# A change to a kernel

A Trainium2 kernel in Tile. Each change is traced through the code before it is run; then its result is given, and at the end why.

## The inputs

The reference program's inputs, by name, type and shape:

~~~text
L0_attn_x: float32 [8, 1024, 256]
L0_attn_Wq: float32 [256, 256]
L0_attn_bq: float32 [256]
L0_attn_Wk: float32 [256, 256]
L0_attn_bk: float32 [256]
L0_attn_Wv: float32 [256, 256]
L0_attn_bv: float32 [256]
L0_attn_Wo: float32 [256, 256]
L0_attn_bo: float32 [256]
L0_ffn_w_freq_real: float32 [256, 256]
L0_ffn_w_freq_imag: float32 [256, 256]
L0_ffn_bias: float32 [256]
L1_attn_W_kqv: float32 [256, 768]
L1_attn_m: float32 [16, 1, 1]
L1_ffn_ln1_weight: float32 [256]
L1_ffn_ln1_bias: float32 [256]
L1_ffn_ln2_weight: float32 [256]
L1_ffn_ln2_bias: float32 [256]
L1_ffn_qkv_weight: float32 [512, 256]
L1_ffn_proj_weight: float32 [256, 256]
L1_ffn_router_weight: float32 [256, 8]
L1_ffn_moe_w1: float32 [8, 256, 1024]
L1_ffn_moe_w2: float32 [8, 1024, 256]
~~~

## The kernel

This version passes the check below. Parts that the changes do not touch are left out, as marked.

~~~python
from contextlib import ExitStack
import concourse.bass as bass
import concourse.tile as tile
from concourse import mybir
from concourse.masks import make_identity
from concourse._compat import with_exitstack
F32 = mybir.dt.float32
I32 = mybir.dt.int32
AF = mybir.ActivationFunctionType
ALU = mybir.AluOpType
AX = mybir.AxisListType
PSUM = bass.MemoryType.PSUM
DRAM = bass.MemoryType.DRAM
P = 128
EPS = 1e-5
NEG = -1e9
MASKED = -1e30
@with_exitstack
def kernel_body(
    ctx: ExitStack,
    tc: tile.TileContext,
    x: bass.AP,
# ... lines 23 to 36 left out
    ln1w: bass.AP,
# ... lines 38 to 47 left out
):
    nc = tc.nc
    N, S, D = x.shape
    H = m1.shape[1]
    HD = D // H
    E, _, F = w1.shape
    NB = S // P
    NT = N * NB
    CAP = -(-(N * S * 2 * 5) // (E * 4))
    GS = 512 if CAP % 512 == 0 else P
    SH = min(S, 512)
    TG = min(NB, 4)
    NHG = H // 4
    ctx.enter_context(nc.allow_non_contiguous_dma(reason="small parameter layouts"))
    const = ctx.enter_context(tc.tile_pool(name="const", bufs=1))
    xpool = ctx.enter_context(tc.tile_pool(name="xres", bufs=1))
    ps_big = ctx.enter_context(tc.tile_pool(name="ps_big", bufs=2, space=PSUM))
    ps_s = ctx.enter_context(tc.tile_pool(name="ps_s", bufs=2, space=PSUM))
    ps_pv = ctx.enter_context(tc.tile_pool(name="ps_pv", bufs=1, space=PSUM))
    dram = ctx.enter_context(tc.tile_pool(name="dram", bufs=1, space=DRAM))
    small = ctx.enter_context(tc.tile_pool(name="small", bufs=4))
    def big(name):
        return ps_big.tile([P, 1024], F32, tag="big", name=name)
    def quarter(name):
        return ps_s.tile([P, 512], F32, tag="s", name=name)
    xt = []
    for n in range(N):
        t = xpool.tile([P, NB, D], F32, tag=f"x{n}", name=f"x{n}")
        nc.sync.dma_start(out=t, in_=x[n].rearrange("(j p) d -> p j d", p=P))
        xt.append(t)
    def load_w(ap, name, width, pool=const):
        t = pool.tile([P, 2, width], F32, tag=name, name=name)
        nc.scalar.dma_start(out=t, in_=ap.rearrange("(c p) f -> p c f", p=P))
        return t
    def load_col(ap, name, pool=const):
        t = pool.tile([P, 2], F32, tag=name, name=name)
        nc.gpsimd.dma_start(out=t, in_=ap.rearrange("(c p) -> p c", p=P))
        return t
    def load_row(ap, name, width, pool=const):
        t = pool.tile([P, width], F32, tag=name, name=name)
        nc.gpsimd.dma_start(out=t, in_=ap.partition_broadcast(P))
        return t
    first = ExitStack()
    early = first.enter_context(tc.tile_pool(name="early", bufs=1))
# ... lines 92 to 95 left out
    wqk_s = early.tile([P, 2, 2, 512], F32, tag="wqk_s", name="wqk_s")
    nc.scalar.dma_start(out=wqk_s, in_=wqk1.rearrange("(c p) t f -> p c t f", p=P))
    wv1_s = load_w(wv1, "wv1_s", 512, early)
# ... lines 99 to 103 left out
    m_r = load_row(m1[0], "m_r", H, early)
    wqkv_s = load_w(wqkv, "wqkv_s", 512)
    wproj_s = load_w(wproj, "wproj_s", D)
# ... lines 107 to 111 left out
    ident = const.tile([P, P], F32, tag="ident", name="ident")
    make_identity(nc, ident)
    mhalf = const.tile([P, max(N, NB)], F32, tag="mhalf", name="mhalf")
    nc.gpsimd.memset(mhalf, -0.5)
    rel = early.tile([P, S], F32, tag="rel", name="rel")
    nc.gpsimd.iota(
        rel,
        pattern=[[1, S]],
        base=-(S - P),
        channel_multiplier=-1,
        allow_small_or_imprecise_dtypes=True,
    )
    cmask = early.tile([P, P], F32, tag="cmask", name="cmask")
    nc.gpsimd.memset(cmask, 0.0)
    nc.gpsimd.affine_select(
        out=cmask,
        in_=cmask,
        pattern=[[-1, P]],
        compare_op=ALU.is_ge,
        fill=MASKED,
        base=0,
        channel_multiplier=1,
    )
    xg = dram.tile([E * CAP, D], F32, tag="xg", name="xg")
    yb = dram.tile([E * CAP, D], F32, tag="yb", name="yb")
    zero = const.tile([P, D], F32, tag="zero", name="zero")
# ... lines 138 to 144 left out
    def evacuate(dst, src):
        state["flip"] ^= 1
        if state["flip"]:
            nc.vector.tensor_copy(out=dst, in_=src)
        else:
            nc.scalar.copy(out=dst, in_=src)
    def evacuate_affine(dst, src, w, b):
        state["flip"] ^= 1
        if state["flip"]:
            nc.vector.tensor_scalar(
                out=dst, in0=src, scalar1=w, scalar2=b, op0=ALU.mult, op1=ALU.add
            )
        else:
            nc.scalar.activation(dst, src, AF.Identity, bias=b, scale=w)
    def transpose_blocks(dst, src, nblk, name, affine=None):
        for c in range(2):
            for j0 in range(0, nblk, 4):
                jn = min(4, nblk - j0)
                pt = quarter(f"{name}_{c}_{j0}")
                for j in range(jn):
                    nc.tensor.transpose(
                        pt[:, j * P : (j + 1) * P],
                        src[:, j0 + j, c * P : (c + 1) * P],
                        ident,
                    )
                d = dst[:, c, j0 * P : (j0 + jn) * P]
                if affine is None:
                    evacuate(d, pt[:, : jn * P])
                else:
                    w, b = affine
                    evacuate_affine(d, pt[:, : jn * P], w[:, c : c + 1], b[:, c : c + 1])
    def layernorm(outs, ins, name):
        g = len(ins)
        st = small.tile([P, g, 6], F32, tag="ln_st", name=f"{name}_st", padded_shape=[P, 8, 6])
        mv = small.tile([P, g, 2], F32, tag="ln_mv", name=f"{name}_mv", padded_shape=[P, 8, 2])
        rs = small.tile([P, g], F32, tag="ln_rs", name=f"{name}_rs", padded_shape=[P, 8])
        for i in range(g):
            nc.vector.bn_stats(out=st[:, i, :], in_=ins[i])
            nc.vector.bn_aggr(out=mv[:, i, :], in_=st[:, i, :])
        nc.gpsimd.tensor_scalar(
            out=rs, in0=mv[:, :, 1], scalar1=EPS, scalar2=None, op0=ALU.add
        )
        nc.gpsimd.tensor_tensor(out=rs, in0=rs, in1=mhalf[:, :g], op=ALU.pow)
        for i in range(g):
            nc.vector.tensor_scalar(
                out=outs[i],
                in0=ins[i],
                scalar1=mv[:, i, 0:1],
                scalar2=rs[:, i : i + 1],
                op0=ALU.subtract,
                op1=ALU.mult,
            )
    def token_matmul(ps, lhs_t, j0, jn, rhs, width=D):
        for j in range(jn):
            for c in range(2):
                nc.tensor.matmul(
                    ps[:, j * width : (j + 1) * width],
                    lhsT=lhs_t[:, c, (j0 + j) * P : (j0 + j + 1) * P],
                    rhs=rhs[:, c, :],
                    start=(c == 0),
                    stop=(c == 1),
                )
    def feature_matmul(ps, rhs_t, w, o0):
        for s0 in range(0, S, SH):
            for c in range(2):
                nc.tensor.matmul(
                    ps[:, s0 : s0 + SH],
                    lhsT=w[:, c, o0 : o0 + P],
                    rhs=rhs_t[:, c, s0 : s0 + SH],
                    start=(c == 0),
                    stop=(c == 1),
                )
    weff = early.tile([P, 2, D], F32, tag="weff", name="weff")
    with tc.tile_pool(name="dftp", bufs=1) as dp:
        trig = dp.tile([P, 3, 2, D], F32, tag="trig", name="trig")
        nc.scalar.dma_start(out=trig, in_=dft.rearrange("t (c p) f -> p t c f", p=P))
        wri = dp.tile([P, 2, 2, D], F32, tag="wri", name="wri")
        nc.scalar.dma_start(out=wri[:, 0], in_=wfr.rearrange("(c p) f -> p c f", p=P))
        nc.scalar.dma_start(out=wri[:, 1], in_=wfi.rearrange("(c p) f -> p c f", p=P))
        ab = dp.tile([P, 2, 2, D], F32, tag="ab", name="ab")
# ... lines 225 to 253 left out
    with (
        tc.tile_pool(name="xT", bufs=2) as xtp,
        tc.tile_pool(name="rows", bufs=7) as rows,
        tc.tile_pool(name="qkv1", bufs=1) as qkvp,
        tc.tile_pool(name="pT", bufs=4) as ptp,
        tc.tile_pool(name="stat", bufs=3) as stat,
    ):
        def row(name):
            return rows.tile([P, 1024], F32, tag="row", name=name)[:, :S]
        def elu(ps, bias, name):
            z = row(f"{name}_z")
            nc.scalar.activation(z, ps[:, :S], AF.Identity, bias=bias)
            e = row(f"{name}_e")
            nc.vector.tensor_scalar(out=e, in0=z, scalar1=0.0, scalar2=None, op0=ALU.min)
            nc.scalar.activation(e, e, AF.Exp)
            nc.vector.scalar_tensor_tensor(
                out=z, in0=e, scalar=-1.0, in1=z, op0=ALU.add, op1=ALU.max
            )
            return z
        for n in range(N):
            xn = xt[n]
            blocks = [xn[:, j, :] for j in range(NB)]
            xT = xtp.tile([P, 2, S], F32, tag="xT", name=f"xTa{n}")
            transpose_blocks(xT, xn, NB, f"ta{n}")
            vT = xtp.tile([P, 2, S], F32, tag="xT", name=f"vT{n}")
            for hc in range(2):
                sums = stat.tile([P, 2], F32, tag="sums", name=f"sums{n}_{hc}")
# ... lines 281 to 293 left out
                ps = big(f"v{n}_{hc}")
# ... lines 295 to 304 left out
                ps = big(f"q{n}_{hc}")
# ... lines 306 to 326 left out
            for j0 in range(0, NB, TG):
                ps = big(f"o{n}_{j0}")
                token_matmul(ps, vT, j0, TG, wo_s)
                g = rows.tile([P, 1024], F32, tag="row", name=f"g{n}_{j0}")
# ... lines 331 to 341 left out
            layernorm(blocks, blocks, f"lna{n}")
            xT = xtp.tile([P, 2, S], F32, tag="xT", name=f"xTb{n}")
            transpose_blocks(xT, xn, NB, f"tb{n}")
            for j0 in range(0, NB, TG):
                ps = big(f"f{n}_{j0}")
                token_matmul(ps, xT, j0, TG, weff)
                g = rows.tile([P, 1024], F32, tag="row", name=f"fg{n}_{j0}")
# ... lines 349 to 358 left out
            layernorm(blocks, blocks, f"lnb{n}")
            xT = xtp.tile([P, 2, S], F32, tag="xT", name=f"xTc{n}")
            transpose_blocks(xT, xn, NB, f"tc{n}")
            qk = qkvp.tile([P, 2, NHG, S], F32, tag="qk", name=f"qk{n}")
            for t in range(2):
                for g in range(NHG):
# ... lines 365 to 374 left out
                    if t == 0:
                        nc.scalar.mul(out=qk[:, t, g, :], in_=ps[:, :S], mul=1.0 / D**0.5)
                    else:
                        nc.vector.tensor_copy(out=qk[:, t, g, :], in_=ps[:, :S])
            vv = qkvp.tile([P, NB, 512], F32, tag="vv", name=f"vv{n}")
            for j0 in range(0, NB, 2):
                ps = big(f"vv{n}_{j0}")
                token_matmul(ps, xT, j0, 2, wv1_s, 512)
                evacuate(vv[:, j0 : j0 + 2, :].rearrange("p j d -> p (j d)"), ps)
            units = [(h, i) for h in range(H) for i in range(NB)]
            bias, stats, sums4, outs, probs, probs_t = {}, {}, {}, {}, {}, {}
            def scores(h, i):
                g, r0 = h // 4, 32 * (h % 4)
                if i == 0:
                    rb = row(f"rb{n}_{h}")
                    nc.gpsimd.tensor_scalar(
                        out=rb,
                        in0=rel,
                        scalar1=m_r[:, h : h + 1],
                        scalar2=1.0,
                        op0=ALU.mult,
                        op1=ALU.mult,
                    )
                    nc.gpsimd.tensor_tensor(
                        out=rb[:, S - P :], in0=rb[:, S - P :], in1=cmask, op=ALU.add
                    )
                    bias[h] = rb
                    stats[h] = stat.tile([P, NB], F32, tag="nmax", name=f"nmax{n}_{h}")
                    if h % 4 == 0:
                        sums4[g] = stat.tile([P, 4, NB], F32, tag="rsum", name=f"rsum{n}_{g}")
                rb, nmax, rsum = bias[h], stats[h], sums4[g][:, h % 4, :]
                nk = (i + 1) * P
                ps = big(f"s{n}_{h}_{i}")
                for k0 in range(0, nk, 512):
                    kn = min(512, nk - k0)
                    nc.tensor.matmul(
                        ps[:, k0 : k0 + kn],
                        lhsT=qk[r0 : r0 + 32, 0, g, i * P : (i + 1) * P],
                        rhs=qk[r0 : r0 + 32, 1, g, k0 : k0 + kn],
                        start=True,
                        stop=True,
                    )
                t = rows.tile([P, 1024], F32, tag="row", name=f"t{n}_{h}_{i}")
                nc.vector.tensor_tensor_reduce(
                    out=t[:, :nk],
                    in0=ps[:, :nk],
                    in1=rb[:, S - nk :],
                    scale=-1.0,
                    scalar=3.0e38,
                    op0=ALU.add,
                    op1=ALU.min,
                    accum_out=nmax[:, i : i + 1],
                )
                nc.scalar.activation(
                    t[:, :nk],
                    t[:, :nk],
                    AF.Exp,
                    bias=nmax[:, i : i + 1],
                    scale=-1.0,
                    accum_out=rsum[:, i : i + 1],
                )
                probs[h, i] = t
            def transposed(h, i):
                t = probs.pop((h, i))
                probs_t[h, i] = []
                for k0 in range(0, i + 1, 4):
                    kn = min(4, i + 1 - k0)
                    pt = quarter(f"pt{n}_{h}_{i}_{k0}")
                    for k in range(kn):
                        nc.tensor.transpose(
                            pt[:, k * P : (k + 1) * P],
                            t[:, (k0 + k) * P : (k0 + k + 1) * P],
                            ident,
                        )
                    pT = ptp.tile([P, 512], F32, tag="pT", name=f"pT{n}_{h}_{i}_{k0}")
                    evacuate(pT[:, : kn * P], pt[:, : kn * P])
                    probs_t[h, i] += [pT[:, k * P : (k + 1) * P] for k in range(kn)]
            def products(h, i):
                g, r0 = h // 4, 32 * (h % 4)
                if r0 == 0 and i == 0:
                    outs[g] = ps_pv.tile([P, 1024], F32, tag="pv", name=f"pv{n}_{g}")
                pv = outs[g]
                for k, pT in enumerate(probs_t.pop((h, i))):
                    nc.tensor.matmul(
                        pv[r0 : r0 + 32, i * P : (i + 1) * P],
                        lhsT=vv[:, k, h * 32 : (h + 1) * 32],
                        rhs=pT,
                        start=(k == 0),
                        stop=(k == i),
                    )
                if r0 < 96 or i < NB - 1:
                    return
                rsum = sums4[g]
                nc.vector.reciprocal(out=rsum, in_=rsum)
                o = row(f"ov{n}_{g}")
                evacuate(o, pv[:, :S])
                for i0 in range(0, NB, TG):
                    po = quarter(f"po{n}_{g}_{i0}")
                    for k in range(TG):
                        nc.tensor.transpose(
                            po[:, k * P : (k + 1) * P], o[:, (i0 + k) * P : (i0 + k + 1) * P], ident
                        )
                    ah = stat.tile([P, TG, 4, HD], F32, tag="ah", name=f"ah{n}_{g}_{i0}")
                    nc.vector.tensor_tensor(
                        out=ah,
                        in0=po[:, : TG * P].rearrange("p (i h d) -> p i h d", h=4, d=32)[
                            :, :, :, :HD
                        ],
                        in1=rsum[:, :, i0 : i0 + TG]
                        .rearrange("p h i -> p i h")
                        .unsqueeze(3)
                        .to_broadcast([P, TG, 4, HD]),
                        op=ALU.mult,
                    )
                    xh = xn[:, i0 : i0 + TG, g * 4 * HD : (g + 1) * 4 * HD]
                    nc.gpsimd.tensor_tensor(
                        out=xh, in0=xh, in1=ah.rearrange("p i h d -> p i (h d)"), op=ALU.add
                    )
            for step in range(len(units) + 3):
                if step < len(units):
                    scores(*units[step])
                if 0 <= step - 2 < len(units):
                    transposed(*units[step - 2])
                if step >= 3:
                    products(*units[step - 3])
            layernorm(blocks, blocks, f"lnc{n}")
    first.close()
    logits = const.tile([P, N, NB, E], F32, tag="logits", name="logits")
    route = ctx.enter_context(tc.tile_pool(name="route", bufs=1))
    idx_put = route.tile([P, 2, NT], I32, tag="idx_put", name="idx_put")
    idx_get = route.tile([P, 2, NT], I32, tag="idx_get", name="idx_get")
    wts = route.tile([P, 2, NT], F32, tag="wts", name="wts")
    with ExitStack() as disp:
        xmp = disp.enter_context(tc.tile_pool(name="xm", bufs=1))
        xm = [
            xmp.tile([P, N, D], F32, tag=f"xm{j}", name=f"xm{j}") for j in range(NB)
        ]
        with (
            tc.tile_pool(name="lT", bufs=2) as ltp,
            tc.tile_pool(name="qd", bufs=2) as qdp,
            tc.tile_pool(name="prod", bufs=2) as prp,
            tc.tile_pool(name="sc", bufs=1) as scp,
        ):
            QH = 4
            for j in range(NB):
                here = [xt[n][:, j, :] for n in range(N)]
                mine = [xm[j][:, n, :] for n in range(N)]
                layernorm(mine, here, f"ln1_{j}")
                lT = ltp.tile([P, 2, N * P], F32, tag="lT", name=f"l1T{j}")
                transpose_blocks(lT, xm[j], N, f"td{j}", affine=(ln1w_c, ln1b_c))
                qq = qdp.tile([P, N, D], F32, tag="qa", name=f"qq{j}")
                kv = qdp.tile([P, N, D], F32, tag="kv", name=f"kv{j}")
# ... lines 527 to 540 left out
                def by_kv(a):
                    return a.rearrange("p s (g r d) -> p s g r d", r=2, d=HD)
                kv4 = kv.rearrange("p s (t g d) -> p s t g d", t=2, d=HD)
                keys, values = kv4[:, :, 0], kv4[:, :, 1]
                sc = scp.tile([P, N, N, H], F32, tag="sc", name=f"sc{j}")
                nc.gpsimd.memset(sc, NEG * HD**0.5)
                for b in range(N):
                    for s0 in range(b, N, QH):
                        sn = min(QH, N - s0)
                        pr = prp.tile([P, QH, D], F32, tag="pr", name=f"pr{j}_{b}_{s0}")
# ... lines 551 to 564 left out
                mx = scp.tile([P, N * H], F32, tag="mx", name=f"mx{j}")
# ... lines 566 to 585 left out
                acc = qdp.tile([P, N, D], F32, tag="qa", name=f"acc{j}")
                for b in range(N):
                    for s0 in range(b, N, QH):
# ... lines 589 to 591 left out
                        else:
                            pr = prp.tile([P, QH, D], F32, tag="pr", name=f"pa{j}_{b}_{s0}")
# ... lines 594 to 611 left out
                aT = ltp.tile([P, 2, N * P], F32, tag="lT", name=f"aT{j}")
# ... lines 613 to 629 left out
                rT = ltp.tile([P, 2, N * P], F32, tag="lT", name=f"rT{j}")
# ... lines 631 to 645 left out
        with tc.tile_pool(name="rt", bufs=1) as rt:
            def te(name):
                return rt.tile([P, NT, E], F32, tag=name, name=name)
            def t1(name):
                return rt.tile([P, NT], F32, tag=name, name=name)
            def bc(a):
                return a.unsqueeze(2).to_broadcast([P, NT, E])
# ... lines 653 to 660 left out
            before = rt.tile([P, P], F32, tag="before", name="before")
# ... lines 662 to 671 left out
            ones = rt.tile([P, P], F32, tag="ones", name="ones")
            nc.gpsimd.memset(ones, 1.0)
            ones_t = rt.tile([P, NT], F32, tag="ones_t", name="ones_t")
# ... lines 675 to 784 left out
    FC = F // P
    GB = GS // P
    with (
        tc.tile_pool(name="we", bufs=2) as we,
        tc.tile_pool(name="xe", bufs=3) as xe,
        tc.tile_pool(name="he", bufs=2) as he,
    ):
        for e in range(E):
            w1_s = we.tile([P, 2, F], F32, tag="w1_s", name=f"w1_{e}")
            nc.scalar.dma_start(out=w1_s, in_=w1[e].rearrange("(c p) f -> p c f", p=P))
            w2_s = we.tile([P, FC, D], F32, tag="w2_s", name=f"w2_{e}")
            nc.scalar.dma_start(out=w2_s, in_=w2[e].rearrange("(c p) d -> p c d", p=P))
            for g0 in range(e * CAP, (e + 1) * CAP, GS):
                xin = xe.tile([P, GB, D], F32, tag="xin", name=f"xin{g0}")
# ... lines 799 to 801 left out
                xeT = he.tile([P, 2, GS], F32, tag="xeT", name=f"xeT{g0}")
                transpose_blocks(xeT, xin, GB, f"tg{g0}", affine=(ln2w_c, ln2b_c))
                hT = he.tile([P, FC, GS], F32, tag="hT", name=f"hT{g0}")
# ... lines 805 to 815 left out
                yo = xe.tile([P, GB, D], F32, tag="yo", name=f"yo{g0}")
# ... lines 817 to 832 left out
    with tc.tile_pool(name="yg", bufs=8) as yg:
        for n in range(N):
            blocks = [xt[n][:, j, :] for j in range(NB)]
            for j in range(NB):
                for k in range(2):
                    tt = n * NB + j
                    y = yg.tile([P, D], F32, tag="y", name=f"yk{tt}_{k}")
# ... lines 840 to 848 left out
                    nc.vector.scalar_tensor_tensor(
                        out=blocks[j],
                        in0=y,
                        scalar=wts[:, k, tt : tt + 1],
                        in1=blocks[j],
# ... lines 854 to 856 left out
            layernorm(blocks, blocks, f"lnd{n}")
            nc.sync.dma_start(out=out[n].rearrange("(j p) d -> p j d", p=P), in_=xt[n])
def _laid_out(inputs):
    import numpy as np
    g = {k: np.ascontiguousarray(v) for k, v in inputs.items()}
    D = g["L0_attn_Wq"].shape[0]
    H = g["L1_attn_m"].shape[0]
    HD = D // H
    kqv = g["L1_attn_W_kqv"]
    heads = np.zeros((D, 3, H, 32), kqv.dtype)
    heads[..., :HD] = kqv.reshape(D, 3, H, HD)
    qkv = g["L1_ffn_qkv_weight"].reshape(H // 2, 4, HD, D)
    qkv = np.concatenate(
        [qkv[:, :2].reshape(-1, D), qkv[:, 2].reshape(-1, D), qkv[:, 3].reshape(-1, D)]
    )
    angle = np.outer(np.arange(D), np.arange(D)) % D * (2 * np.pi / D)
    dft = np.stack([np.cos(angle), np.sin(angle), -np.sin(angle)]) / D**0.5
    return {
        "x": g["L0_attn_x"],
        "wq0": g["L0_attn_Wq"],
        "bq0": g["L0_attn_bq"],
        "wk0": g["L0_attn_Wk"],
        "bk0": g["L0_attn_bk"],
        "wv0": g["L0_attn_Wv"],
        "bv0": g["L0_attn_bv"],
        "wo0": g["L0_attn_Wo"],
        "bo0": g["L0_attn_bo"],
        "wfr": g["L0_ffn_w_freq_real"],
        "wfi": g["L0_ffn_w_freq_imag"],
        "fbias": g["L0_ffn_bias"],
        "wqk1": np.ascontiguousarray(heads[:, [1, 0]]).reshape(D, 2, H * 32),
        "wv1": np.ascontiguousarray(heads[:, 2]).reshape(D, H * 32),
        "m1": g["L1_attn_m"].reshape(1, H),
        "ln1w": g["L1_ffn_ln1_weight"],
        "ln1b": g["L1_ffn_ln1_bias"],
        "ln2w": g["L1_ffn_ln2_weight"],
        "ln2b": g["L1_ffn_ln2_bias"],
        "wqkv": np.ascontiguousarray(qkv.T),
        "wproj": np.ascontiguousarray(g["L1_ffn_proj_weight"].T),
        "wrout": g["L1_ffn_router_weight"],
        "w1": g["L1_ffn_moe_w1"],
        "w2": g["L1_ffn_moe_w2"],
        "dft": dft.astype(np.float32),
    }
def kernel(**inputs):
# ... lines 902 to 904 left out
    arrays, args = {}, {}
    for name, a in _laid_out(inputs).items():
        arrays[f"in_{name}"] = a
        args[name] = nc.dram_tensor(
            f"in_{name}", a.shape, mybir.dt.from_np(a.dtype), kind="ExternalInput"
        ).ap()
    out = nc.dram_tensor("out_0", args["x"].shape, F32, kind="ExternalOutput").ap()
# ... lines 912 to 916 left out
~~~

## The check

Each version is built for the chip and then run in the instruction-level simulator with its race detector on. The run must end, and the outputs must be finite and agree with the reference within bounds. A version can fail by a data race, a semaphore race, a deadlock, NaN or inf, wrong values, a read of memory that it has not written, or a refusal by the build. The simulator fills memory that was never written with NaN and refuses most reads of bytes that still belong to an earlier tile. Tile gives a tile its slot at its first write; tiles of one tag take their slots in the order in which the code first writes them, while other ready work may be reordered; a deadlock over slots is found when the kernel is built.

## Change 1, to the kernel above

~~~diff
--- before.py
+++ after.py
@@ -34,6 +34,7 @@
     wqk1: bass.AP,
     wv1: bass.AP,
     m1: bass.AP,
+    pos: bass.AP,
     ln1w: bass.AP,
     ln1b: bass.AP,
     ln2w: bass.AP,
@@ -48,7 +49,7 @@
 ):
     nc = tc.nc
     N, S, D = x.shape
-    H = m1.shape[1]
+    H = m1.shape[1] * 4
     HD = D // H
     E, _, F = w1.shape
     NB = S // P
@@ -60,21 +61,15 @@
     NHG = H // 4
     ctx.enter_context(nc.allow_non_contiguous_dma(reason="small parameter layouts"))
     const = ctx.enter_context(tc.tile_pool(name="const", bufs=1))
-    xpool = ctx.enter_context(tc.tile_pool(name="xres", bufs=1))
     ps_big = ctx.enter_context(tc.tile_pool(name="ps_big", bufs=2, space=PSUM))
-    ps_s = ctx.enter_context(tc.tile_pool(name="ps_s", bufs=2, space=PSUM))
-    ps_pv = ctx.enter_context(tc.tile_pool(name="ps_pv", bufs=1, space=PSUM))
     dram = ctx.enter_context(tc.tile_pool(name="dram", bufs=1, space=DRAM))
     small = ctx.enter_context(tc.tile_pool(name="small", bufs=4))
     def big(name):
         return ps_big.tile([P, 1024], F32, tag="big", name=name)
+    quarters = []
     def quarter(name):
-        return ps_s.tile([P, 512], F32, tag="s", name=name)
-    xt = []
-    for n in range(N):
-        t = xpool.tile([P, NB, D], F32, tag=f"x{n}", name=f"x{n}")
-        nc.sync.dma_start(out=t, in_=x[n].rearrange("(j p) d -> p j d", p=P))
-        xt.append(t)
+        return quarters[-1].tile([P, 512], F32, tag="s", name=name)
+    xmid = dram.tile([N * S, D], F32, tag="xmid", name="xmid")
     def load_w(ap, name, width, pool=const):
         t = pool.tile([P, 2, width], F32, tag=name, name=name)
         nc.scalar.dma_start(out=t, in_=ap.rearrange("(c p) f -> p c f", p=P))
@@ -88,6 +83,7 @@
         nc.gpsimd.dma_start(out=t, in_=ap.partition_broadcast(P))
         return t
     first = ExitStack()
+    quarters.append(first.enter_context(tc.tile_pool(name="ps_s1", bufs=1, space=PSUM)))
     early = first.enter_context(tc.tile_pool(name="early", bufs=1))
     wk_s = load_w(wk0, "wk_s", D, early)
     wv_s = load_w(wv0, "wv_s", D, early)
@@ -95,15 +91,18 @@
     wo_s = load_w(wo0, "wo_s", D, early)
     wqk_s = early.tile([P, 2, 2, 512], F32, tag="wqk_s", name="wqk_s")
     nc.scalar.dma_start(out=wqk_s, in_=wqk1.rearrange("(c p) t f -> p c t f", p=P))
-    wv1_s = load_w(wv1, "wv1_s", 512, early)
+    wv1_s = load_w(wv1, "wv1_s", D, early)
     bq_c = load_col(bq0, "bq_c", early)
     bk_c = load_col(bk0, "bk_c", early)
     bv_c = load_col(bv0, "bv_c", early)
     bo_r = load_row(bo0, "bo_r", D, early)
     fb_r = load_row(fbias, "fb_r", D, early)
-    m_r = load_row(m1[0], "m_r", H, early)
-    wqkv_s = load_w(wqkv, "wqkv_s", 512)
-    wproj_s = load_w(wproj, "wproj_s", D)
+    m_c = early.tile([P, NHG], F32, tag="m_c", name="m_c")
+    nc.gpsimd.dma_start(out=m_c, in_=m1)
+    kpos = early.tile([P, S], F32, tag="kpos", name="kpos")
+    nc.sync.dma_start(out=kpos, in_=pos[0])
+    qpos = early.tile([P, S], F32, tag="qpos", name="qpos")
+    nc.sync.dma_start(out=qpos, in_=pos[1])
     wrout_s = load_w(wrout, "wrout_s", E)
     ln1w_c = load_col(ln1w, "ln1w_c")
     ln1b_c = load_col(ln1b, "ln1b_c")
@@ -113,19 +112,11 @@
     make_identity(nc, ident)
     mhalf = const.tile([P, max(N, NB)], F32, tag="mhalf", name="mhalf")
     nc.gpsimd.memset(mhalf, -0.5)
-    rel = early.tile([P, S], F32, tag="rel", name="rel")
-    nc.gpsimd.iota(
-        rel,
-        pattern=[[1, S]],
-        base=-(S - P),
-        channel_multiplier=-1,
-        allow_small_or_imprecise_dtypes=True,
-    )
-    cmask = early.tile([P, P], F32, tag="cmask", name="cmask")
+    cmask = early.tile([P, S], F32, tag="cmask", name="cmask")
     nc.gpsimd.memset(cmask, 0.0)
     nc.gpsimd.affine_select(
-        out=cmask,
-        in_=cmask,
+        out=cmask[:, S - P :],
+        in_=cmask[:, S - P :],
         pattern=[[-1, P]],
         compare_op=ALU.is_ge,
         fill=MASKED,
@@ -251,13 +242,31 @@
                     )
                     n_mm += 1
             nc.vector.tensor_copy(out=weff[:, dc, :], in_=pt[:, :D])
+    VE = 32
     with (
+        tc.tile_pool(name="xr", bufs=2) as xrp,
         tc.tile_pool(name="xT", bufs=2) as xtp,
-        tc.tile_pool(name="rows", bufs=7) as rows,
-        tc.tile_pool(name="qkv1", bufs=1) as qkvp,
-        tc.tile_pool(name="pT", bufs=4) as ptp,
-        tc.tile_pool(name="stat", bufs=3) as stat,
+        tc.tile_pool(name="rows", bufs=4) as rows,
+        tc.tile_pool(name="keys", bufs=6) as keyp,
+        tc.tile_pool(name="query", bufs=5) as queryp,
+        tc.tile_pool(name="query1", bufs=2) as query1p,
+        tc.tile_pool(name="vals", bufs=1) as valp,
+        tc.tile_pool(name="pT", bufs=3) as ptp,
+        tc.tile_pool(name="diag", bufs=2) as diagp,
+        tc.tile_pool(name="outs", bufs=2) as outp,
+        tc.tile_pool(name="stat", bufs=2) as stat,
+        tc.tile_pool(name="ps_st", bufs=1, space=PSUM) as ps_st,
+        tc.tile_pool(name="ps_pv", bufs=1, space=PSUM) as ps_pv,
     ):
+        vvs, nms = [], []
+        for u in range(2):
+            t = valp.tile([P, NB, H, VE], F32, tag=f"vv{u}", name=f"vv{u}")
+            nc.gpsimd.memset(t, 0.0)
+            nc.gpsimd.memset(t[:, :, :, HD : HD + 1], 1.0)
+            vvs.append(t)
+            t = valp.tile([P, NB, P], F32, tag=f"nm{u}", name=f"nm{u}")
+            nc.gpsimd.memset(t, 0.0)
+            nms.append(t)
         def row(name):
             return rows.tile([P, 1024], F32, tag="row", name=name)[:, :S]
         def elu(ps, bias, name):
@@ -270,11 +279,15 @@
                 out=z, in0=e, scalar=-1.0, in1=z, op0=ALU.add, op1=ALU.max
             )
             return z
-        for n in range(N):
-            xn = xt[n]
+        xs, keys, queries, queries1 = {}, {}, {}, {}
+        def pre(n):
+            xn = xrp.tile([P, NB, D], F32, tag="x", name=f"x{n}")
+            nc.sync.dma_start(out=xn, in_=x[n].rearrange("(j p) d -> p j d", p=P))
+            xs[n] = xn
             blocks = [xn[:, j, :] for j in range(NB)]
             xT = xtp.tile([P, 2, S], F32, tag="xT", name=f"xTa{n}")
             transpose_blocks(xT, xn, NB, f"ta{n}")
+            yield
             vT = xtp.tile([P, 2, S], F32, tag="xT", name=f"vT{n}")
             for hc in range(2):
                 sums = stat.tile([P, 2], F32, tag="sums", name=f"sums{n}_{hc}")
@@ -291,6 +304,7 @@
                     op1=ALU.add,
                     accum_out=sums[:, 0:1],
                 )
+                yield
                 ps = big(f"v{n}_{hc}")
                 feature_matmul(ps, xT, wv_s, hc * P)
                 nc.vector.scalar_tensor_tensor(
@@ -302,6 +316,7 @@
                     op1=ALU.mult,
                     accum_out=sums[:, 1:2],
                 )
+                yield
                 ps = big(f"q{n}_{hc}")
                 feature_matmul(ps, xT, wq_s, hc * P)
                 qf = elu(ps, bq_c[:, hc : hc + 1], f"q{n}_{hc}")
@@ -324,6 +339,7 @@
                     op0=ALU.mult,
                     op1=ALU.mult,
                 )
+                yield
             for j0 in range(0, NB, TG):
                 ps = big(f"o{n}_{j0}")
                 token_matmul(ps, vT, j0, TG, wo_s)
@@ -339,9 +355,12 @@
                 nc.gpsimd.tensor_tensor(
                     out=xn[:, j0 : j0 + TG, :], in0=xn[:, j0 : j0 + TG, :], in1=g3, op=ALU.add
                 )
+                yield
             layernorm(blocks, blocks, f"lna{n}")
+            yield
             xT = xtp.tile([P, 2, S], F32, tag="xT", name=f"xTb{n}")
             transpose_blocks(xT, xn, NB, f"tb{n}")
+            yield
             for j0 in range(0, NB, TG):
                 ps = big(f"f{n}_{j0}")
                 token_matmul(ps, xT, j0, TG, weff)
@@ -356,12 +375,23 @@
                 nc.gpsimd.tensor_tensor(
                     out=xn[:, j0 : j0 + TG, :], in0=xn[:, j0 : j0 + TG, :], in1=g3, op=ALU.add
                 )
+                yield
             layernorm(blocks, blocks, f"lnb{n}")
+            yield
             xT = xtp.tile([P, 2, S], F32, tag="xT", name=f"xTc{n}")
             transpose_blocks(xT, xn, NB, f"tc{n}")
-            qk = qkvp.tile([P, 2, NHG, S], F32, tag="qk", name=f"qk{n}")
-            for t in range(2):
-                for g in range(NHG):
+            yield
+            vv = vvs[n % 2]
+            for j0 in range(0, NB, TG):
+                ps = big(f"vv{n}_{j0}")
+                token_matmul(ps, xT, j0, TG, wv1_s)
+                nc.scalar.copy(
+                    out=vv[:, j0 : j0 + TG, :, :HD],
+                    in_=ps[:, : TG * D].rearrange("p (j h d) -> p j h d", j=TG, d=HD),
+                )
+                yield
+            for g in range(NHG):
+                for t in (1, 0):
                     ps = big(f"qk{n}_{t}_{g}")
                     for s0 in range(0, S, SH):
                         for c in range(2):
@@ -373,132 +403,201 @@
                                 stop=(c == 1),
                             )
                     if t == 0:
-                        nc.scalar.mul(out=qk[:, t, g, :], in_=ps[:, :S], mul=1.0 / D**0.5)
+                        qt = queryp.tile([P, 1024], F32, tag="query", name=f"qt{n}_{g}")
+                        nc.vector.scalar_tensor_tensor(
+                            out=qt[:, :S],
+                            in0=qpos,
+                            scalar=m_c[:, g : g + 1],
+                            in1=ps[:, :S],
+                            op0=ALU.mult,
+                            op1=ALU.add,
+                        )
+                        queries[n, g] = qt
                     else:
-                        nc.vector.tensor_copy(out=qk[:, t, g, :], in_=ps[:, :S])
-            vv = qkvp.tile([P, NB, 512], F32, tag="vv", name=f"vv{n}")
-            for j0 in range(0, NB, 2):
-                ps = big(f"vv{n}_{j0}")
-                token_matmul(ps, xT, j0, 2, wv1_s, 512)
-                evacuate(vv[:, j0 : j0 + 2, :].rearrange("p j d -> p (j d)"), ps)
-            units = [(h, i) for h in range(H) for i in range(NB)]
-            bias, stats, sums4, outs, probs, probs_t = {}, {}, {}, {}, {}, {}
-            def scores(h, i):
-                g, r0 = h // 4, 32 * (h % 4)
-                if i == 0:
-                    rb = row(f"rb{n}_{h}")
-                    nc.gpsimd.tensor_scalar(
-                        out=rb,
-                        in0=rel,
-                        scalar1=m_r[:, h : h + 1],
-                        scalar2=1.0,
-                        op0=ALU.mult,
-                        op1=ALU.mult,
+                        kt = keyp.tile([P, 1024], F32, tag="keys", name=f"kt{n}_{g}")
+                        nc.vector.scalar_tensor_tensor(
+                            out=kt[:, :S],
+                            in0=ps[:, :S],
+                            scalar=1.0 / D**0.5,
+                            in1=kpos,
+                            op0=ALU.mult,
+                            op1=ALU.add,
+                        )
+                        keys[n, g] = kt
+                    yield
+        def maxima(n, g):
+            kt, qt, nm = keys[n, g], queries[n, g], nms[g % 2]
+            qt1 = query1p.tile([P, 1024], F32, tag="query1", name=f"qu{n}_{g}")
+            queries1[n, g] = qt1
+            for i in range(NB):
+                nk = (i + 1) * P
+                for pair in range(2):
+                    pss = [big(f"s{n}_{g}_{i}_{2 * pair + u}") for u in range(2)]
+                    for k0 in range(0, nk, 512):
+                        kn = min(512, nk - k0)
+                        for u in range(2):
+                            r0 = 32 * (2 * pair + u)
+                            nc.tensor.matmul(
+                                pss[u][:, k0 : k0 + kn],
+                                lhsT=qt[r0 : r0 + 32, i * P : (i + 1) * P],
+                                rhs=kt[r0 : r0 + 32, k0 : k0 + kn],
+                                start=True,
+                                stop=True,
+                            )
+                    for u in range(2):
+                        col = 32 * (2 * pair + u) + HD
+                        nc.vector.tensor_tensor_reduce(
+                            out=pss[u][:, :nk],
+                            in0=pss[u][:, :nk],
+                            in1=cmask[:, S - nk :],
+                            scale=-1.0,
+                            scalar=3.0e38,
+                            op0=ALU.add,
+                            op1=ALU.min,
+                            accum_out=nm[:, i, col : col + 1],
+                        )
+                    yield
+                if i % 4 == 3:
+                    i0 = i - 3
+                    pt = quarter(f"nt{n}_{g}_{i0}")
+                    for k in range(4):
+                        nc.tensor.transpose(pt[:, k * P : (k + 1) * P], nm[:, i0 + k, :], ident)
+                    nc.vector.tensor_tensor(
+                        out=qt1[:, i0 * P : (i0 + 4) * P],
+                        in0=pt,
+                        in1=qt[:, i0 * P : (i0 + 4) * P],
+                        op=ALU.add,
                     )
-                    nc.gpsimd.tensor_tensor(
-                        out=rb[:, S - P :], in0=rb[:, S - P :], in1=cmask, op=ALU.add
+        def weights(n, g):
+            xn, kt, qt1, vv = xs[n], keys[n, g], queries1[n, g], vvs[n % 2]
+            waiting = []
+            pvs = {}
+            def products(pT, q0, kb, last, pair, off, w):
+                if q0 not in pvs:
+                    pvs[q0] = ps_pv.tile([P, 512], F32, tag="pv", name=f"pv{n}_{g}_{q0}")
+                pv = pvs[q0]
+                for u in range(2):
+                    hh = 2 * pair + u
+                    nc.tensor.matmul(
+                        pv[32 * hh : 32 * hh + 32, off : off + w],
+                        lhsT=vv[:, kb, 4 * g + hh, :],
+                        rhs=pT[:, u, :w],
+                        start=(kb == 0),
+                        stop=last,
                     )
-                    bias[h] = rb
-                    stats[h] = stat.tile([P, NB], F32, tag="nmax", name=f"nmax{n}_{h}")
-                    if h % 4 == 0:
-                        sums4[g] = stat.tile([P, 4, NB], F32, tag="rsum", name=f"rsum{n}_{g}")
-                rb, nmax, rsum = bias[h], stats[h], sums4[g][:, h % 4, :]
-                nk = (i + 1) * P
-                ps = big(f"s{n}_{h}_{i}")
-                for k0 in range(0, nk, 512):
-                    kn = min(512, nk - k0)
-                    nc.tensor.matmul(
-                        ps[:, k0 : k0 + kn],
-                        lhsT=qk[r0 : r0 + 32, 0, g, i * P : (i + 1) * P],
-                        rhs=qk[r0 : r0 + 32, 1, g, k0 : k0 + kn],
-                        start=True,
-                        stop=True,
+            def finish(q0):
+                pv = pvs[q0]
+                o = outp.tile([P, 512], F32, tag="o", name=f"ov{n}_{g}_{q0}")
+                nc.scalar.copy(out=o, in_=pv)
+                po = quarter(f"po{n}_{g}_{q0}")
+                for k in range(4):
+                    nc.tensor.transpose(
+                        po[:, k * P : (k + 1) * P], o[:, k * P : (k + 1) * P], ident
                     )
-                t = rows.tile([P, 1024], F32, tag="row", name=f"t{n}_{h}_{i}")
-                nc.vector.tensor_tensor_reduce(
-                    out=t[:, :nk],
-                    in0=ps[:, :nk],
-                    in1=rb[:, S - nk :],
-                    scale=-1.0,
-                    scalar=3.0e38,
-                    op0=ALU.add,
-                    op1=ALU.min,
-                    accum_out=nmax[:, i : i + 1],
-                )
-                nc.scalar.activation(
-                    t[:, :nk],
-                    t[:, :nk],
-                    AF.Exp,
-                    bias=nmax[:, i : i + 1],
-                    scale=-1.0,
-                    accum_out=rsum[:, i : i + 1],
-                )
-                probs[h, i] = t
-            def transposed(h, i):
-                t = probs.pop((h, i))
-                probs_t[h, i] = []
-                for k0 in range(0, i + 1, 4):
-                    kn = min(4, i + 1 - k0)
-                    pt = quarter(f"pt{n}_{h}_{i}_{k0}")
-                    for k in range(kn):
-                        nc.tensor.transpose(
-                            pt[:, k * P : (k + 1) * P],
-                            t[:, (k0 + k) * P : (k0 + k + 1) * P],
-                            ident,
-                        )
-                    pT = ptp.tile([P, 512], F32, tag="pT", name=f"pT{n}_{h}_{i}_{k0}")
-                    evacuate(pT[:, : kn * P], pt[:, : kn * P])
-                    probs_t[h, i] += [pT[:, k * P : (k + 1) * P] for k in range(kn)]
-            def products(h, i):
-                g, r0 = h // 4, 32 * (h % 4)
-                if r0 == 0 and i == 0:
-                    outs[g] = ps_pv.tile([P, 1024], F32, tag="pv", name=f"pv{n}_{g}")
-                pv = outs[g]
-                for k, pT in enumerate(probs_t.pop((h, i))):
-                    nc.tensor.matmul(
-                        pv[r0 : r0 + 32, i * P : (i + 1) * P],
-                        lhsT=vv[:, k, h * 32 : (h + 1) * 32],
-                        rhs=pT,
-                        start=(k == 0),
-                        stop=(k == i),
-                    )
-                if r0 < 96 or i < NB - 1:
-                    return
-                rsum = sums4[g]
-                nc.vector.reciprocal(out=rsum, in_=rsum)
-                o = row(f"ov{n}_{g}")
-                evacuate(o, pv[:, :S])
-                for i0 in range(0, NB, TG):
-                    po = quarter(f"po{n}_{g}_{i0}")
-                    for k in range(TG):
-                        nc.tensor.transpose(
-                            po[:, k * P : (k + 1) * P], o[:, (i0 + k) * P : (i0 + k + 1) * P], ident
-                        )
-                    ah = stat.tile([P, TG, 4, HD], F32, tag="ah", name=f"ah{n}_{g}_{i0}")
-                    nc.vector.tensor_tensor(
-                        out=ah,
-                        in0=po[:, : TG * P].rearrange("p (i h d) -> p i h d", h=4, d=32)[
-                            :, :, :, :HD
-                        ],
-                        in1=rsum[:, :, i0 : i0 + TG]
-                        .rearrange("p h i -> p i h")
-                        .unsqueeze(3)
-                        .to_broadcast([P, TG, 4, HD]),
-                        op=ALU.mult,
-                    )
-                    xh = xn[:, i0 : i0 + TG, g * 4 * HD : (g + 1) * 4 * HD]
-                    nc.gpsimd.tensor_tensor(
-                        out=xh, in0=xh, in1=ah.rearrange("p i h d -> p i (h d)"), op=ALU.add
-                    )
-            for step in range(len(units) + 3):
-                if step < len(units):
-                    scores(*units[step])
-                if 0 <= step - 2 < len(units):
-                    transposed(*units[step - 2])
-                if step >= 3:
-                    products(*units[step - 3])
+                po4 = po.rearrange("p (i h e) -> p i h e", h=4, e=VE)
+                rs = stat.tile([P, 4, 4], F32, tag="rsum", name=f"rs{n}_{g}_{q0}")
+                nc.vector.reciprocal(out=rs, in_=po4[:, :, :, HD])
+                ah = outp.tile([P, 4, 4, HD], F32, tag="ah", name=f"ah{n}_{g}_{q0}")
+                nc.vector.tensor_tensor(
+                    out=ah,
+                    in0=po4[:, :, :, :HD],
+                    in1=rs.unsqueeze(3).to_broadcast([P, 4, 4, HD]),
+                    op=ALU.mult,
+                )
+                i0 = q0 // P
+                xh_ = xn[:, i0 : i0 + 4, g * 4 * HD : (g + 1) * 4 * HD]
+                nc.gpsimd.tensor_tensor(
+                    out=xh_, in0=xh_, in1=ah.rearrange("p i h d -> p i (h d)"), op=ALU.add
+                )
+            def due(keep):
+                while len(waiting) > keep:
+                    f, args = waiting.pop(0)
+                    f(*args)
+            for q0 in range(0, S, 512):
+                nkb = (q0 + 512) // P
+                for kb in range(nkb):
+                    off = max(0, kb * P - q0)
+                    w = 512 - off
+                    for pair in range(2):
+                        st = ps_st.tile([P, 2, 512], F32, tag="st", name=f"st{n}_{g}_{q0}_{kb}_{pair}")
+                        for u in range(2):
+                            r0 = 32 * (2 * pair + u)
+                            nc.tensor.matmul(
+                                st[:, u, :w],
+                                lhsT=kt[r0 : r0 + 32, kb * P : (kb + 1) * P],
+                                rhs=qt1[r0 : r0 + 32, q0 + off : q0 + 512],
+                                start=True,
+                                stop=True,
+                            )
+                        pT = ptp.tile([P, 2, 512], F32, tag="pT", name=f"pT{n}_{g}_{q0}_{kb}_{pair}")
+                        d = P if kb * P >= q0 else 0
+                        if d:
+                            dg = diagp.tile([P, 2, P], F32, tag="dg", name=f"dg{n}_{g}_{q0}_{kb}_{pair}")
+                            nc.scalar.copy(out=dg, in_=st[:, :, :P])
+                            nc.gpsimd.affine_select(
+                                out=dg,
+                                in_=dg,
+                                pattern=[[0, 2], [1, P]],
+                                compare_op=ALU.is_ge,
+                                fill=MASKED,
+                                base=0,
+                                channel_multiplier=-1,
+                            )
+                        if w > d:
+                            nc.scalar.activation(pT[:, :, d:w], st[:, :, d:w], AF.Exp)
+                        if d:
+                            nc.scalar.activation(pT[:, :, :P], dg, AF.Exp)
+                        waiting.append((products, (pT, q0, kb, kb == nkb - 1, pair, off, w)))
+                        if kb == nkb - 1 and pair == 1:
+                            waiting.append((finish, (q0,)))
+                        due(2)
+                        yield
+            due(0)
+        def after(n):
+            xn = xs.pop(n)
+            blocks = [xn[:, j, :] for j in range(NB)]
             layernorm(blocks, blocks, f"lnc{n}")
+            nc.sync.dma_start(
+                out=xmid[n * S : (n + 1) * S, :].rearrange("(j p) d -> p j d", p=P), in_=xn
+            )
+        def drain(steps):
+            for _ in steps:
+                pass
+        PRE_STEPS = 27
+        drain(pre(0))
+        drain(maxima(0, 0))
+        ahead = iter(())
+        for n in range(N):
+            for g in range(NHG):
+                if g == 0 and n + 1 < N:
+                    ahead = pre(n + 1)
+                if g == NHG - 1:
+                    drain(ahead)
+                nxt = (n, g + 1) if g + 1 < NHG else (n + 1, 0)
+                other = maxima(*nxt) if nxt[0] < N else iter(())
+                done_a = done_p = 0
+                for k, _ in enumerate(weights(n, g)):
+                    while done_a * 24 < (k + 1) * 16:
+                        next(other, None)
+                        done_a += 1
+                    if g < NHG - 1:
+                        while done_p * 24 < (k + 1) * 10:
+                            next(ahead, None)
+                            done_p += 1
+                drain(other)
+            after(n)
     first.close()
+    quarters.append(ctx.enter_context(tc.tile_pool(name="ps_s2", bufs=2, space=PSUM)))
+    wqkv_s = load_w(wqkv, "wqkv_s", 512)
+    wproj_s = load_w(wproj, "wproj_s", D)
+    xpool = ctx.enter_context(tc.tile_pool(name="xres", bufs=1))
+    xh = []
+    for j in range(NB):
+        t = xpool.tile([P, N, D], F32, tag=f"x{j}", name=f"xh{j}")
+        nc.sync.dma_start(
+            out=t, in_=xmid.rearrange("(n j p) d -> j p n d", j=NB, p=P)[j]
+        )
+        xh.append(t)
     logits = const.tile([P, N, NB, E], F32, tag="logits", name="logits")
     route = ctx.enter_context(tc.tile_pool(name="route", bufs=1))
     idx_put = route.tile([P, 2, NT], I32, tag="idx_put", name="idx_put")
@@ -517,7 +616,7 @@
         ):
             QH = 4
             for j in range(NB):
-                here = [xt[n][:, j, :] for n in range(N)]
+                here = [xh[j][:, n, :] for n in range(N)]
                 mine = [xm[j][:, n, :] for n in range(N)]
                 layernorm(mine, here, f"ln1_{j}")
                 lT = ltp.tile([P, 2, N * P], F32, tag="lT", name=f"l1T{j}")
@@ -831,9 +930,10 @@
                     out=yb[g0 : g0 + GS, :].rearrange("(b p) d -> p b d", p=P), in_=yo
                 )
     with tc.tile_pool(name="yg", bufs=8) as yg:
-        for n in range(N):
-            blocks = [xt[n][:, j, :] for j in range(NB)]
-            for j in range(NB):
+        outv = out.rearrange("n (j p) d -> j p n d", p=P)
+        for j in range(NB):
+            blocks = [xh[j][:, n, :] for n in range(N)]
+            for n in range(N):
                 for k in range(2):
                     tt = n * NB + j
                     y = yg.tile([P, D], F32, tag="y", name=f"yk{tt}_{k}")
@@ -847,15 +947,15 @@
                         bounds_check=E * CAP - 1,
                     )
                     nc.vector.scalar_tensor_tensor(
-                        out=blocks[j],
+                        out=blocks[n],
                         in0=y,
                         scalar=wts[:, k, tt : tt + 1],
-                        in1=blocks[j],
+                        in1=blocks[n],
                         op0=ALU.mult,
                         op1=ALU.add,
                     )
-            layernorm(blocks, blocks, f"lnd{n}")
-            nc.sync.dma_start(out=out[n].rearrange("(j p) d -> p j d", p=P), in_=xt[n])
+            layernorm(blocks, blocks, f"lnd{j}")
+            nc.sync.dma_start(out=outv[j], in_=xh[j])
 def _laid_out(inputs):
     import numpy as np
     g = {k: np.ascontiguousarray(v) for k, v in inputs.items()}
@@ -865,6 +965,14 @@
     kqv = g["L1_attn_W_kqv"]
     heads = np.zeros((D, 3, H, 32), kqv.dtype)
     heads[..., :HD] = kqv.reshape(D, 3, H, HD)
+    S = g["L0_attn_x"].shape[1]
+    at = np.arange(S)
+    pos = np.zeros((2, 4, 32, S), np.float32)
+    pos[0, :, HD : HD + 2] = 1.0
+    pos[1, :, HD + 1] = -(at % 128 - 64)
+    for b in range(S // 128):
+        pos[0, :, HD + 2 + b] = at - 128 * b - 64
+        pos[1, :, HD + 2 + b] = at // 128 == b
     qkv = g["L1_ffn_qkv_weight"].reshape(H // 2, 4, HD, D)
     qkv = np.concatenate(
         [qkv[:, :2].reshape(-1, D), qkv[:, 2].reshape(-1, D), qkv[:, 3].reshape(-1, D)]
@@ -885,8 +993,9 @@
         "wfi": g["L0_ffn_w_freq_imag"],
         "fbias": g["L0_ffn_bias"],
         "wqk1": np.ascontiguousarray(heads[:, [1, 0]]).reshape(D, 2, H * 32),
-        "wv1": np.ascontiguousarray(heads[:, 2]).reshape(D, H * 32),
-        "m1": g["L1_attn_m"].reshape(1, H),
+        "wv1": np.ascontiguousarray(kqv[:, 2 * D :]),
+        "m1": np.repeat(g["L1_attn_m"].reshape(H // 4, 4).T, 32, axis=0),
+        "pos": pos.reshape(2, 128, S),
         "ln1w": g["L1_ffn_ln1_weight"],
         "ln1b": g["L1_ffn_ln1_bias"],
         "ln2w": g["L1_ffn_ln2_weight"],
~~~

### Trace

1. The hunks, in order.
   - Signature: new `pos`. `H = m1.shape[1] * 4`.
   - `xres` is no longer opened early. `ps_s` and `ps_pv` move, `quarter` uses `quarters[-1]`, and the DRAM tile `xmid` is new.
   - Loads: `wv1_s` width D, `m_c`, `kpos`, `qpos`. `rel` is gone and `cmask` is [P, S].
   - Attention: new pools, `vvs`, `nms`, and the generators `pre`, `maxima`, `weights`, plus `after`.
   - After `first.close()`: `ps_s2`, `wqkv_s`, `wproj_s`, `xres`, and `xh` by block j.
   - Tail: loops by j, `outv`. Host: `pos`, `wv1`, `m1`.

2. Shapes. The wqk tile's 512 columns equal H*32, so H=16. `load_col` gives D=256, so HD=16. The host `m1` is reshape(4,4).T repeated by 32, giving [128,4], so H=4*4=16 and NHG=4. Row 32*hh+r, column g holds m[4g+hh], the head in that quadrant. `row` tiles of 1024 and `nt` groups of four fit S=1024, NB=8. Position rows reach HD+2+7=25, under 32.

3. Does the position product equal m(k-q)? Key rows: row 16 = 1, row 17 = 1, row 18+b = k-128b-64. Query rows times m: row 17 = -(q%128-64), row 18+b = 1 only in block b. The sum is m(k-128b-64-q%128+64) = m(k-q). The old bias was `rel` at column S-nk+k, which is k-iP-p, the same. The scale 1/D**0.5 moved from query to key, so the product is unchanged. Padding rows of `heads` are zero, and every row of `kt` and `qt` is written over :S.

4. Does query row 16 disturb the maxima? It is 0 in `qt`, so the raw scores stay clean. `tensor_tensor_reduce` writes -max to `nm[:, i, 32*hh+16]`, and the rest of `nm` comes from `memset(t, 0.0)`. Transposing puts -max on row 32*hh+16, and `qt1 = pt + qt` changes that row only. Key row 16 is 1, so st = score - max. `cmask` is zero except in the last P columns, and `in1=cmask[:, S - nk :]` ends on the diagonal block. At i=0 only the masked P columns are used; at i=7 all 1024 are.

5. Causal side in `weights`. At q0=0, kb=0: off=0, w=512, d=128. At kb=3: off=384, w=128, and `w > d` is false. At q0=512, kb=2: off=0, d=0, the whole width is past keys. At kb=7: off=384, d=128. For partition k and column q, `affine_select` evaluates q-k>=0, so future keys get -1e30 and Exp gives 0. `dg` is copied to SBUF first, so GpSimd touches no PSUM. `pT` is written on [0,P) and [d,w), exactly what `rhs=pT[:, u, :w]` reads.

6. PSUM banks: big 2*2=4, ps_s1 1, ps_st 2, ps_pv 1, total 8, exactly full. After `first.close()`: 4+2=6. Row tiles: `pss[0]` and `pss[1]` are separate tiles. `st[:, u, :]` is 512 fp32, one bank per u, so the two row tiles never share one. The products have K=128, so one row tile with four column tiles shares the pv bank on disjoint quadrants, which the Trainium skill's tensor-engine and PSUM pages allow.

7. Accumulation in pv: does a start clear a neighbour? The Trainium skill's PSUM page has `first_mm` clear the bank over the written quadrants only. For each hh, kb=0 writes all 512 columns of its quadrant with start, later kb add on [off,512) with bits set, and no second start hits that quadrant in this tile. The stop flag covers only columns 384:512 at the last kb, while `finish` reads all 512. That page says `last_mm` has no observable effect and permits a synchronised partial read, so the data is complete. Whether a builder check wants a stop on each column is not settled by that page; this remains a small open risk.

8. Can the deferred products starve `pT` (3 slots)? After `due(2)` at most two entries remain, so pT number i needs the slot of i-3, whose products are already issued. `finish` entries only make the queue hold fewer products. pv for q0=512 is first written by a product that follows `finish(0)` in the list. `due(0)` runs when the generator is exhausted, before `drain(other)`.

9. Generator counts. `weights` yields 8+16=24. `maxima` yields 16, advanced by `done_a * 24 < (k + 1) * 16` to 16. The code after the last yield, the second `nt` transpose, needs a seventeenth call, made by `drain(other)` before the next `weights`. `pre` yields 1+6+2+1+1+2+1+1+2+8=25. Ten calls per g for g=0..2 exhaust it in g=2. `PRE_STEPS` is unused.

10. Slots over those trips.
    - Keys, 6: key(1,2) takes key(0,0)'s slot at call 22, in g=2. key(1,3) takes key(0,1)'s at call 24. Both readers finished in g=0 and g=1.
    - Query, 5: q(1,1) at call 21 needs q(0,0), last read in maxima(0,0). q(1,3) at call 25 needs q(0,2), last read in maxima(0,2), drained in g=1.
    - Query1, 2: the tile for g+1 replaces g-1, already consumed.
    - xr, 2: x2 starts at n=1, after `after(0)` stored x0.
    - `vvs[(n+1)%2]` was last read by weights(n-1).
    - big, 2: a maxima pair needs both, and no earlier big tile stays open across a yield in the printed code.
    - quarter, 1: each tile is consumed by its own evacuation before another is written.
    - rows fell to 4: per hc k_z, k_e, q_z, q_e and perhaps temporaries. Lines 281-326 are partly left out.

11. SBUF in attention, bytes per partition. early: 8192 (four weights) + 8192 + 2048 + 96 + 2048 + 32 + 8192 (kpos, qpos) + 4096 (cmask) + 2048 (weff) = 34944. const, taking N=E=8: 4096+2048+64+128+512+32+1024+2048 = 9952. small: 4*288 = 1152. Attention pools: xr, xT and rows 49152, keys 24576, query 20480, query1 8192, vals 32768+8192, pT 12288, diag 2048, outs 6144, stat about 256, giving 164096. The sum is about 210144, against about 208 KiB, so about 2,700 are spare. The margin is thin but positive. The later phase keeps its old contents.

12. Values. `vv[:, j, h, :HD]` takes feature h*16+d from `kqv[:, 2D:]`, the old heads[:, 2] without padding. Column 16 is 1, so pv row 32*hh+16 is the row sum, and `po4[:, :, :, HD]` reads it after the transpose. Each query's largest score gives an Exp near 1, which keeps the sum positive, and rows 17..31 are written zeros. No NaN path opens.

13. New operands. Each vector op has at most one PSUM tensor (`ps` with qpos or kpos, `pt` with `qt`). PSUM outputs are fp32. Operands at partitions 32*hh are legal row tiles.

14. `xmid` and the tail. Writer rows n*S+j*128+p, reader "(n j p) d -> j p n d"[j], the same rows. Both go through a tracked DRAM tile, so the reload waits on all stores. The tail keeps tt=n*NB+j, `blocks[n]` is xh[j][:, n, :], and `outv[j]` matches. Whether the left-out lines 613-645 still name `xt` cannot be seen; `here` is the printed list for that residual.

15. Weighing. No fault was found. Residual risks are the margin of about 2,700 bytes, the partial stop in pv, and four row slots. The riskiest new access is the read of all pv columns in `nc.scalar.copy(out=o, in_=pv)`; it is closed by kb=0 writing 512 columns with `start=(kb == 0)` and by `finish` following the last product. The forecast is a pass.

Verdict before the run: it passes the check (chance of passing: 82 in 100).

### Result

The version passed the check. It also gave the right result on a Trainium2 chip.

## Why change 1 passed

A near version deadlocked:

~~~text
DeadlockException: Deadlock detected!
Tile count_18943 (needed by I-18944, InstMatmult from kernel.py::807) is waiting for a slot of tag 's' of pool 'ps_s' (bufs=1); all of that tag's slots are held by prefix_18941.
If the tiles on a line above must be live at the same time, raise bufs= for their tag or give some of them another tag.
  line 1017, in kernel: with tile.TileContext(nc) as tc:
~~~

From that version to this one (the hunks that bear on the fault; 4 others are left out):

~~~diff
--- before.py
+++ after.py
@@ -63,11 +63,11 @@
     const = ctx.enter_context(tc.tile_pool(name="const", bufs=1))
     ps_big = ctx.enter_context(tc.tile_pool(name="ps_big", bufs=2, space=PSUM))
-    ps_s = ctx.enter_context(tc.tile_pool(name="ps_s", bufs=1, space=PSUM))
     dram = ctx.enter_context(tc.tile_pool(name="dram", bufs=1, space=DRAM))
     small = ctx.enter_context(tc.tile_pool(name="small", bufs=4))
     def big(name):
         return ps_big.tile([P, 1024], F32, tag="big", name=name)
+    quarters = []
     def quarter(name):
-        return ps_s.tile([P, 512], F32, tag="s", name=name)
+        return quarters[-1].tile([P, 512], F32, tag="s", name=name)
     xmid = dram.tile([N * S, D], F32, tag="xmid", name="xmid")
     def load_w(ap, name, width, pool=const):
@@ -84,4 +84,5 @@
         return t
     first = ExitStack()
+    quarters.append(first.enter_context(tc.tile_pool(name="ps_s1", bufs=1, space=PSUM)))
     early = first.enter_context(tc.tile_pool(name="early", bufs=1))
     wk_s = load_w(wk0, "wk_s", D, early)
@@ -585,4 +588,5 @@
             after(n)
     first.close()
+    quarters.append(ctx.enter_context(tc.tile_pool(name="ps_s2", bufs=2, space=PSUM)))
     wqkv_s = load_w(wqkv, "wqkv_s", 512)
     wproj_s = load_w(wproj, "wproj_s", D)
~~~

The easiest break is the routing code, where `prefix` and `count` use tag `s`. In the near version one `ps_s` pool with `bufs=1` served the whole kernel. The message says `count_18943` waits for that tag's slot while `prefix_18941` holds it, and it reports this as a deadlock. The rule comes from the message: tiles of one tag that are live together need that many `bufs`.

Attention fills PSUM: `big` 4 banks, `ps_st` 2, `ps_pv` 1, so one bank is left for `ps_s1`. There each quarter tile is evacuated before the next is written.

`first.close()` then ends `ps_s1`; `ps_st` and `ps_pv` have already closed. `quarters.append(ctx.enter_context(tc.tile_pool(name="ps_s2", bufs=2, space=PSUM)))` gives the routing two slots, as the original `ps_s` had, and PSUM then holds 4 + 2 = 6 banks. `quarter` reads `quarters[-1]`, so every later call uses that pool.

The routing lines are left out; that `count` is written while `prefix` is still needed is known from the message. Four hunks between the two versions are not printed; the message names only tag `s` of pool `ps_s`, which the printed hunks change.

The trace in hindsight. Step 6 comes nearest: 8 banks during attention, 6 after `first.close()`. The counts recompute: 25 yields in `pre`, 16 in `maxima`, 24 in `weights`, about 210,100 bytes and about 2,700 spare. The gap is that step 10 tests the quarter slots only in attention and never asks which quarter tiles live together in routing, so the real risk was closed by a bank sum alone. Steps 7, 10 and 14 left doubts on the partial stop, the four row slots, and `xt` in left-out lines; the pass settles all three for this build.

To carry over. When a change cuts `bufs` of a PSUM tag shared by several phases, count the tiles of that tag live together in each phase, and check that the pool serving a later phase still has as many slots as before.
